# A change to a kernel

A Trainium2 kernel in raw Bass. Each change is traced through the code before it is run; then its result is given, and at the end why.

## The inputs

From the reference program:

~~~python
kernel_name = 'mk_xattn_ffn_d1_seqx_r4_e65c50'
~~~

The reference program's inputs, by name, type and shape:

~~~text
x: float32 [4, 512, 512]
fside_BxS2xS2_0: float32 [4, 512, 512]
ctx_1024: float32 [4, 512, 256]
L0_ffn_router_w: float32 [512, 8]
L0_ffn_gate_proj: float32 [8, 512, 256]
L0_ffn_up_proj: float32 [8, 512, 256]
L0_ffn_down_proj: float32 [8, 256, 512]
~~~

## The kernel

This version passes the check below. Parts that the changes do not touch are left out, as marked.

~~~python
from contextlib import ExitStack
from functools import partial
import concourse.bass as bass
from concourse import mybir
F32 = mybir.dt.float32
F16 = mybir.dt.float16
BF16 = mybir.dt.bfloat16
I32 = mybir.dt.int32
ALU = mybir.AluOpType
ACT = mybir.ActivationFunctionType
AX = mybir.AxisListType
P = 128
LN_EPS = 1e-5
EPS = 1e-6
QMAX = 127.0
ROUND = 12582912.0
X_SCALE = 256.0
A_SCALE = 16.0
C_SCALE = 1024.0
LEAST = 1e30
def in_order(text):
    return [(entry.rsplit(" ", 1)[0], int(entry.rsplit(" ", 1)[1])) for entry in text.split(", ")]
EARLY = 9
FIRST = 11
HALF = P // 2
MIXED_FROM = 15
FAR = 4096.0
SP_ORDER = in_order(
    "load x 0, load w1 0, load expert 0, load expert 1, load w2 0, load expert 2, load expert 3, load x again 0, "
    "load x 1, load expert 4, load expert 5, load w1 1, load expert 6, load expert 7, load expert 8, load x 2, "
    "load expert 9, load expert 10, load w1 2, load expert 11, load expert 12, load x 3, load expert 13, "
    "load expert 14, load expert 15, load expert 16, load w2 1, load w1 3, store x1 0, load expert 17, "
    "load expert 18, store tokens 0, load expert 19, load x again 1, load expert 20, load w2 2, load expert 21, "
    "store x1 1, load expert 22, load expert 23, load w2 3, load x again 2, store tokens 1, store x1 2, "
# ... lines 35 to 67 stand in the diff
    "w1 up 1, w1 scale row 1, w1 transposed 1, x transposed 1, high 9, high 10, normalise 1 2, high 11, high 12, "
    "w2 up 0, w2 transposed 0, w2 scale row 0, rows 1 2, a up 0, high 13, a transposed 0, silu 1, high 14, high 15, "
    "w1 up 2, w1 scale row 2, w1 transposed 2, x up 2, tokens 0, x transposed 2, normalise 1 3, high 16, rows 2 1, "
    "normalise 2 0, scores 0, high 17, high 18, tokens 1, a up 1, silu 2, rows 1 3, a transposed 1, w2 up 1, "
    "scores 1, w2 transposed 1, w2 scale row 1, high 19, high 20, x up 3, tokens 2, tokens 3, scores 2, rows 2 2, "
    "w1 up 3, scores 3, x transposed 3, w1 transposed 3, high 21, w1 scale row 3, high 22, high 23, w2 up 2, "
    "weigh 0, normalise 2 1, a up 2, w2 transposed 2, silu 3, a transposed 2, w2 scale row 2, tokens 4, tokens 5, "
    "x high 0, x high 1, rows 2 3, normalise 2 2, scores 4, x high 2, gate 0, a up 3, gate 1, a high 0, scores 5, "
    "w2 up 3, a transposed 3, w2 transposed 3, gate 2, w2 scale row 3, take y 0, a high 1, weigh 1, x high 3, "
    "x high 4, tokens 6, scores 6, tokens 7, scores 7, a high 2, gate 3, normalise 2 3, gate 4, a high 3, x high 5, "
    "x high 6, weigh 2, take y 1, take y 2, gate 5, x high 7, a high 4, gate 6, take y 3, a high 5, x high 8, "
    "gate 7, a high 6, take y 4, x high 9, x high 10, gate 8, gate 9, take y 5, take y 6, a high 7, a high 8, "
# ... lines 80 to 100 stand in the diff
    ("rows 2 inverse", 0): 18, ("w1 transposed", 1): 6, ("rows 1", 2): 6, ("product 2", 0): 8, ("sort step", 0): 5,
    ("sort step", 1): 3, ("sort step", 2): 3, ("sort step", 3): 3,
}
IN_STRIPS = {("x transposed", 0): 2, ("rows 2 inverse", 0): 4, ("product 2", 0): 2}
class Signals:
    def __init__(self, nc, ctx):
        self.nc, self.ctx, self.made = nc, ctx, {}
    def __call__(self, name):
        if name not in self.made:
            self.made[name] = self.ctx.enter_context(self.nc.semaphore(name))
        return self.made[name]
class Ring:
    def __init__(self, order, banks, filled, taken, uses, every_other=()):
        self.banks, self.filled, self.taken, self.first = banks, filled, taken, {}
        n = 0
        for stage, b in order:
            if stage in uses or (stage, b % 2) in every_other:
                self.first[stage, b] = n
                n += uses.get(stage, 1)
    def before(self, stage, u, b):
        return self.first[stage, b] + u
    def bank(self, n):
        return self.banks[n % len(self.banks)]
    def fill(self, pe, stage, u, b):
        n = self.before(stage, u, b)
        if n >= len(self.banks):
            pe.wait_ge(self.taken, n - len(self.banks) + 1)
# ... lines 128 to 138 left out
def block_kernel(nc, x, w1, w2, router_w, gate_w, up_w, down_w, out):
    B, T, D = x.shape
    O1 = w1.shape[1]
    I = w2.shape[2]
    E, _, F = gate_w.shape
# ... lines 144 to 147 left out
    NT = B * J
    N = B * T
    TOPK = 2
    MIXED = E
    WHOLE = (N * TOPK // HALF - MIXED) // 2
    TILES = WHOLE + MIXED
# ... lines 154 to 160 left out
    GROUPS = [(0, 1), (2,), (3,)]
# ... lines 162 to 167 left out
    tokens_dram = nc.dram_tensor("tokens", (N + P, D), F32).ap()
    with ExitStack() as ctx:
# ... lines 170 to 173 left out
        sem = Signals(nc, ctx)
# ... lines 175 to 188 left out
        scores = sb("scores", [P, NT, E], F32)
# ... lines 190 to 193 left out
        scatter_after = sb("scatter_after", [P, TILES], I32)
# ... lines 195 to 215 left out
        gap = sb("gap", [P, 2, J], F32)
# ... lines 217 to 223 left out
        table = sb("table", [P, 3, P], F16)
# ... lines 225 to 228 left out
        halves = sb("halves", [P, E], F32)
# ... lines 230 to 237 left out
        mixed_pad = sb("mixed_pad", [P, 3, MIXED], F32)
        mixed_at = sb("mixed_at", [P, 2, MIXED], I32)
# ... lines 240 to 250 left out
        columns = sb("columns", [P, 2, TILES], F32)
        unused, row_of_slot = columns[:, 0], columns[:, 1]
# ... lines 253 to 285 left out
        smooth = [tmp(f"smooth{k}", [P, 2, 2, n], F32) for k, n in enumerate(chunks)]
        rmax = tmp("rmax", [P, 2, 2, 2, J, 2], F32)
        scale = tmp("scale", [P, 2, 2, 2, J], F32)
# ... lines 289 to 319 left out
        for i in range(FIRST, TILES):
            act_order.append(("take y", i - 2))
# ... lines 322 to 325 left out
            pe_order += [("up first", i), ("a low", i - 1), ("up rest", i), ("take y", i - 1)]
            act_order += [("a high", i - 1), ("gate", i)]
            dve_order += [("a low", i - 1), ("up", i)]
        act_order += [("take y", TILES - 2), ("a high", TILES - 1), ("take y", TILES - 1)]
        dve_order.append(("a low", TILES - 1))
        pe_order += [("a low", TILES - 1), ("take y", TILES - 1)]
        ring_t = Ring(pe_order, banks(bank_t), sem("t_filled"), sem("t_taken"),
                      {"w1 columns": C, "x columns": C, "w2 columns": IC, "a columns": IC, "x low": 1})
        ring_x = Ring(pe_order, [bank_r[:, 0]], sem("x_row_filled"), sem("x_row_taken"),
                      {"rows 1": 1, "rows 2": 1, "w2 scale row": 1, "place": 1}, [("a low", 0)])
        ring_w = Ring(pe_order, [bank_r[:, 1]], sem("w_row_filled"), sem("w_row_taken"),
                      {"rows 1": 1, "rows 2": 1, "w1 scale row": 1, "sort": 1, "indices": 1, "mixed indices": 1}, [("a low", 1)])
        ring_q = Ring(pe_order, banks(bank_q), sem("q_filled"), sem("q_taken"),
                      {"x transposed": C, "w1 transposed": C, "a transposed": IC, "w2 transposed": IC,
                       "tokens": 2, "scores": 1, "take y": 1})
        ring_h = Ring(pe_order, banks(bank_h), sem("h_filled"), sem("h_taken"), {"product 1": J, "product 2": J, "up first": 1})
# ... lines 342 to 362 left out
        NUMBERS = 5 + B + 2 + 4 + 5 + 3
# ... lines 364 to 376 left out
        def _(sp):
# ... lines 378 to 396 left out
            def load_x_again(b):
                if b == 0:
                    sp.wait_ge(sem("pad_stored"), 16)
                else:
                    sp.wait_ge(sem(f"x1_stored{b - 1}"), 16)
                    sp.wait_ge(sem("xn2_ready"), upto(b - 1, J))
                    ring_q.done(sp, "tokens", 1, 2 * b - 1)
# ... lines 404 to 417 left out
            in_turn(sp_order, {"store pad": store_pad, "load x": load_x, "load w1": load_w1, "load w2": load_w2, "load x again": load_x_again,
                               "store x1": store_x1, "store tokens": store_tokens, "load expert": load_expert})
# ... lines 420 to 427 left out
        def _(pool):
# ... lines 429 to 461 left out
            iota(mixed_pad[:], [[MIXED_FROM * P, 3], [P, MIXED]], N + 1, 1)
# ... lines 463 to 474 left out
            first = NUMBERS - 3
            pool.wait_ge(sem("numbers"), first)
# ... lines 477 to 482 left out
            def deviation(which, b):
                v, r, s = mv[:, b % 2, which], rstd[:, b % 2, which], shift[:, b % 2, which]
                done = sem(f"rstd{which}")
                pool.wait_ge(sem(f"moments{which}"), upto(b, J))
# ... lines 487 to 494 left out
            def root(which, b):
                q, s = ratio[which][:, b % 2], smooth[which][:, b % 2, 1]
                done = sem(f"root{which}")
# ... lines 498 to 504 left out
            def smooth_w1(b):
                ring_w.emptied(pool, "rows 1", 0, b)
                for j in range(0, J, J // 2):
                    rows = w1_in[:, j:j + J // 2, 0:D]
                    pool.tensor_tensor(rows, rows, spread(row_s1[:], [P, J // 2, D], 1), ALU.mult).then_inc(sem("ws_ready"), 1)
            def smooth_w2(b):
                ring_w.emptied(pool, "rows 2", 0, b)
# ... lines 512 to 518 left out
            def gap_of(g):
                m = len(GROUPS[g])
                first = GROUPS[g][0] % 2
                pool.wait_ge(sem("mask_ready"), g + 1)
                pool.tensor_tensor(gap[:, 0:m], best[:, 0, 0:m], best[:, 1, 0:m], ALU.subtract).then_inc(sem("gap_made"), 1)
                pool.wait_ge(sem("gap_made"), g + 1)
                pool.wait_ge(sem("shift1"), GROUPS[g][-1] + 1)
                pool.tensor_tensor(gap[:, 0:m], gap[:, 0:m], rstd[:, first:first + m, 1], ALU.mult).then_inc(sem("gap_ready"), 1)
            def residual(b):
                pool.wait_ge(sem("x_again"), 16 * upto(b, 1))
                for j in range(J):
                    ring_h.emptied(pool, "product 2", j, b)
                    pool.tensor_tensor(x1[:, j], x1[:, j], xn2[:, j], ALU.add).then_inc(sem("x1_ready"), 1)
            started = []
            def gather(i):
                phase = phase_of[i]
                if phase not in started:
                    started.append(phase)
                    pool.wait_ge(sem("pad_stored"), 16)
                    pool.wait_ge(sem("lo_done"), 3 * E)
                    for b in PHASES[phase][3]:
                        pool.wait_ge(sem(f"tokens_stored{b}"), 16)
                    pool.wait_ge(sem("gather_ready"), phase + 1)
                before = xg_before(i)
                if before is not None:
                    ring_t.done(pool, "x low", 0, before)
                rows = tokens_dram[0:T * len(GROUPS[0])] if i < EARLY else tokens_dram
                pool.indirect_dma_start(out=xg(i), out_offset=None, in_=rows,
                                        in_offset=bass.IndirectOffsetOnAxis(ap=gather_at[:, i:i + 1], axis=0)
                                        ).then_inc(gathered(i), 16)
            def add_rows(i, half, rows, at):
                pool.indirect_dma_start(out=out, out_offset=bass.IndirectOffsetOnAxis(ap=at, axis=0), in_=rows, in_offset=None,
                                        compute_op=ALU.add).then_inc(sem(f"added{unit(i, half) % (4 * J)}"), 16)
            def scatter(i):
                phase = phase_of[i]
                if i == PHASES[phase][1]:
                    for b in PHASES[phase][3]:
                        pool.wait_ge(sem(f"x1_stored{b}"), 16)
                    pool.wait_ge(sem("scatter_ready"), phase + 1)
                if phase < 2:
                    before = pool.value_load(scatter_after[0:1, i:i + 1], min_val=1, max_val=1 + UNITS)
                    pool.wait_ge(sem("landed"), before)
                    hold(pool, i)
                elif i == MIXED_FROM:
                    pool.wait_ge(sem("landed"), 1 + MIXED_FROM)
                else:
                    k = i - MIXED_FROM
                    before = pool.value_load(own_after[0:1, k - 1:k], min_val=1, max_val=1 + UNITS)
                    pool.wait_ge(sem("landed"), before)
                    hold(pool, i)
                ring_q.emptied(pool, "take y", 0, i)
                add_rows(i, 0, y(i), scatter_at[:, i:i + 1] if phase < 2 else mixed_at[:, 1, i - MIXED_FROM:i - MIXED_FROM + 1])
            def scatter_over(i):
                k = i - MIXED_FROM
                before = pool.value_load(spill_after[0:1, k:k + 1], min_val=1, max_val=1 + UNITS)
                pool.wait_ge(sem("landed"), before)
                hold(pool, TILES + k)
                add_rows(i, 1, y(i)[0:HALF], mixed_at[0:HALF, 0, k:k + 1])
            in_turn(pool_order, {"gather": gather, "scatter": scatter, "scatter over": scatter_over, "deviation 1": partial(deviation, 0), "deviation 2": partial(deviation, 1),
                                 "root 1": partial(root, 0), "root 2": partial(root, 1), "smooth w1": smooth_w1,
                                 "smooth w2": smooth_w2, "gate times up": gate_times_up, "residual": residual, "gap": gap_of, "low": low})
        @block.vector
        def _(dve):
            def centre(_):
                dve.wait_ge(sem("means"), 1)
                dve.tensor_tensor(rwc[:], rw[:], spread(bank_h[:, 1, 0:E], [P, C, E], 1), ALU.subtract).then_inc(sem("centred"), 1)
            def moments(which, src, b):
                st, m = stats[:, b % 2, which], mv[:, b % 2, which]
# ... lines 587 to 598 left out
                for j in range(J):
                    dve.bn_aggr(m[:, j], st[:, j]).then_inc(sem(f"moments{which}"), 1)
# ... lines 601 to 617 left out
            def smoothing(which, b):
                dve.wait_ge(sem(f"root{which}"), upto(b, 3))
                dve.reciprocal(smooth[which][:, b % 2, 0], smooth[which][:, b % 2, 1]).then_inc(sem(f"smooth{which}"), 1)
            def row_scales(which, side, src, ready, cuts, b):
                done = sem(f"row_max{which}{side}")
                m, s = rmax[:, b % 2, which, side], scale[:, b % 2, which, side]
                for n in range(cuts):
                    rows = slice(n * J // cuts, (n + 1) * J // cuts)
                    dve.wait_ge(ready, upto(b, cuts, n))
                    dve.tensor_reduce(m[:, rows, 0], src[:, rows], AX.X, ALU.max, apply_absolute_value=True).then_inc(done, 1)
# ... lines 628 to 631 left out
            def smooth_x(b):
                row = ring_x.empty(dve, "rows 1", 0, b)
                for j in range(0, J, J // 2):
                    rows = xn[:, j:j + J // 2, 0:D]
                    dve.tensor_tensor(rows, rows, spread(row, [P, J // 2, D], 1), ALU.mult).then_inc(sem("xs_ready"), 1)
                dve.wait_ge(sem("xs_ready"), upto(b, 2))
                dve.sem_inc(ring_x.taken, 1)
            def smooth_a(b):
                row = ring_x.empty(dve, "rows 2", 0, b)
                dve.tensor_tensor(av[:, :, 0:I], av[:, :, 0:I], spread(row[:, 0:I], [P, J, I], 1), ALU.mult).then_inc(sem("as_ready"), 1)
                dve.wait_ge(sem("as_ready"), upto(b, 1))
                dve.sem_inc(ring_x.taken, 1)
            def take_transposed(b):
                if b > 0:
                    ring_h.done(dve, "product 1", J - 1, b - 1)
# ... lines 647 to 649 left out
            def product1(b):
                ring_w.emptied(dve, "w1 scale row", 0, b)
                if b > 0:
                    dve.wait_ge(sem("a_ready"), upto(b - 1, J // 2))
                for j in range(J):
                    bank = ring_h.empty(dve, "product 1", j, b)
                    dve.scalar_tensor_tensor(out=h[:, j], in0=bank, scalar=scale[:, b % 2, 0, 0, j:j + 1], in1=row_w1[:],
                                             op0=ALU.mult, op1=ALU.mult).then_inc(ring_h.taken, 1)
            def product2(b):
                ring_x.emptied(dve, "w2 scale row", 0, b)
                if b > 0:
                    dve.wait_ge(sem(f"tokens_stored{b - 1}"), 16)
                for j in range(J):
                    bank = ring_h.empty(dve, "product 2", j, b)
                    dve.scalar_tensor_tensor(out=xn2[:, j], in0=bank, scalar=scale[:, b % 2, 1, 0, j:j + 1], in1=row_w2[:],
# ... lines 665 to 668 left out
                ins.then_inc(sem("route"), 1)
                dve.wait_ge(sem("route"), steps[0])
            def members(g):
                return len(GROUPS[g]), slice(GROUPS[g][0] * J, (GROUPS[g][-1] + 1) * J)
            def choose(g):
                m, chunk = members(g)
                shape = [P, m, J, E]
                score = scores[:, chunk].rearrange("p (m j) e -> p m j e", j=J)
# ... lines 677 to 684 left out
                for b in GROUPS[g]:
                    ring_q.emptied(dve, "scores", 0, 2 * b + 1)
# ... lines 687 to 697 left out
            def after_sort(step):
                g = group_of[step // K]
                if step == K * (GROUPS[g][-1] + 1) - 1:
                    ring_w.done(dve, "sort", 0, g)
                else:
                    dve.wait_ge(sem("sorted"), step + 1 - g)
            def place(g):
                m, chunk = members(g)
                rank = ring_x.empty(dve, "place", 0, g)
                if g > 0:
                    ring_x.emptied(dve, "place", 0, g - 1)
# ... lines 709 to 718 left out
                ring_x.emptied(dve, "place", 0, g)
# ... lines 720 to 741 left out
            def add_to_table(g):
                bank = ring_w.empty(dve, "sort", 0, g)
                part = bank[:, 0:3 * P].rearrange("p (v l) -> p v l", v=3)
                if g == 0:
                    ins = dve.tensor_copy(table[:], part)
                else:
                    ring_w.emptied(dve, "sort", 0, g - 1)
                    if EARLY and g == 1:
                        ring_w.done(dve, "indices", 0, 0)
                    ins = dve.tensor_tensor(table[:], part, table[:], ALU.add)
                ins.then_inc(ring_w.taken, 1)
            def list_tiles(phase):
                group, start, n, _ = PHASES[phase]
                if phase > 0:
                    ring_w.done(dve, "indices", 0, phase - 1)
                ring_x.emptied(dve, "place", 0, group)
                then(dve.tensor_tensor(count[:], base[group + 1][:], expert_base[:], ALU.subtract))
                if phase > 0:
                    then(dve.tensor_scalar(count[:], count[:], 1.0 / HALF, 0.5 / HALF - 0.5, ALU.mult, ALU.add))
                    then(dve.tensor_scalar(halves[:], count[:], ROUND, ROUND, ALU.add, ALU.subtract))
                    then(dve.tensor_scalar(count[:], halves[:], 0.5, -0.25, ALU.mult, ALU.add))
                    then(dve.tensor_scalar(tiles_of[:, 2], count[:], ROUND, ROUND, ALU.add, ALU.subtract))
                    then(dve.tensor_tensor(tiles_of[:, 0], tiles_of[:, 2], tiles_of[:, 1], ALU.subtract))
                    then(dve.scalar_tensor_tensor(out=tiles_of[:, 3], in0=tiles_of[:, 2], scalar=-2.0, in1=halves[:],
# ... lines 766 to 782 left out
            def tiles_done(phase):
# ... lines 784 to 798 left out
            def mark_halves(_):
                last, odd, even = (ending[:, n:n + 1] for n in range(3))
                own = owners[:, 1]
                then(dve.tensor_tensor(last, slot_row[:], owned_sum[:, 2:3], ALU.is_equal))
                then(dve.tensor_tensor(odd, last, owned_sum[:, 3:4], ALU.mult))
                then(dve.tensor_tensor(even, last, odd, ALU.subtract))
                then(dve.tensor_scalar(own_onehot[:, 0], own, even, None, ALU.mult))
                then(dve.tensor_scalar(own_onehot[:, 1], own, odd, None, ALU.mult))
                for half in range(2):
                    then(dve.tensor_scalar(spill_onehot[:, half], free_at[:], low_at[:, half:half + 1], beyond[:], ALU.is_equal, ALU.mult))
                dve.tensor_tensor(low_onehot[:], spill_onehot[:, 0], own_onehot[:, 1], ALU.add).then_inc(sem("halves_listed"), 1)
            def mixed_turns(_):
                flag, turn = spill_turn[:, 0], spill_turn[:, 1]
                then(dve.tensor_scalar(flag, free_at[:], spilled[:], None, ALU.is_lt))
                then(dve.scalar_tensor_tensor(out=turn, in0=expert_number[:], scalar=2.0, in1=flag, op0=ALU.mult, op1=ALU.add))
                dve.tensor_scalar(own_after[:], turn, MIXED_FROM + 2.0, None, ALU.add).then_inc(sem("turns"), 1)
                dve.scalar_tensor_tensor(out=spill_after[:], in0=turn, scalar=float(MIXED_FROM), in1=flag, op0=ALU.add,
                                         op1=ALU.add).then_inc(sem("turns"), 1)
                dve.wait_ge(sem("turns"), 2)
            def mixed_indices(_):
                cols = slice(MIXED_FROM, MIXED_END)
                bank = ring_w.empty(dve, "mixed indices", 0, 0)
                mixed_out = sorted_out[:, 0:6, cols]
                dve.tensor_copy(mixed_out, bank[:, 0:6 * MIXED].rearrange("p (v t) -> p v t", v=6)).then_inc(ring_w.taken, 1)
                ring_w.emptied(dve, "mixed indices", 0, 0)
                token = mixed_out[:, 0:3]
                then(dve.scalar_tensor_tensor(out=mixed_pad[:], in0=token, scalar=0.0, in1=mixed_pad[:], op0=ALU.is_equal, op1=ALU.mult))
                then(dve.scalar_tensor_tensor(out=mixed_pad[:], in0=token, scalar=-1.0, in1=mixed_pad[:], op0=ALU.add, op1=ALU.add))
                dve.tensor_scalar(gather_at[:, cols], mixed_pad[:, 2], float(N), None, ALU.min).then_inc(sem("gather_ready"), 1)
                dve.tensor_copy(expert_at[:, cols], mixed_out[:, 5]).then_inc(sem("experts_known"), 1)
                dve.tensor_copy(mixed_at[:], mixed_pad[:, 0:2]).then_inc(sem("scatter_ready"), 1)
                then(dve.tensor_tensor(weight_sum[:, cols], mixed_out[:, 3], mixed_out[:, 4], ALU.add))
                dve.tensor_scalar(slot_weight[:, cols], weight_sum[:, cols], 1.0 / (C_SCALE * A_SCALE), None,
                                  ALU.mult).then_inc(sem("weights_ready"), 1)
            def indices(phase):
                _, start, n, _ = PHASES[phase]
                cols = slice(start, start + n)
                bank = ring_w.empty(dve, "indices", 0, phase)
                dve.tensor_copy(sorted_out[:, :, cols], bank[:, 0:7 * n].rearrange("p (v t) -> p v t", v=7)).then_inc(ring_w.taken, 1)
                ring_w.emptied(dve, "indices", 0, phase)
                token = sorted_out[:, 0, cols]
                then(dve.scalar_tensor_tensor(out=unused[:, cols], in0=token, scalar=0.0, in1=pad_row[:, cols], op0=ALU.is_equal,
                                              op1=ALU.mult))
                then(dve.scalar_tensor_tensor(out=row_of_slot[:, cols], in0=token, scalar=-1.0, in1=unused[:, cols], op0=ALU.add,
                                              op1=ALU.add))
                dve.tensor_scalar(gather_at[:, cols], row_of_slot[:, cols], float(N), None, ALU.min).then_inc(sem("gather_ready"), 1)
                dve.tensor_copy(expert_at[:, cols], sorted_out[:, 3, cols]).then_inc(sem("experts_known"), 1)
                then(dve.tensor_copy(scatter_at[:, cols], row_of_slot[:, cols]))
                then(dve.tensor_tensor(weight_sum[:, cols], sorted_out[:, 1, cols], sorted_out[:, 2, cols], ALU.add))
                dve.tensor_scalar(slot_weight[:, cols], weight_sum[:, cols], 1.0 / (C_SCALE * A_SCALE), None,
                                  ALU.mult).then_inc(sem("weights_ready"), 1)
            def ranges(phase):
                _, start, n, _ = PHASES[phase]
                cols = slice(start, start + n)
                first_last, batch = sorted_out[:, 5:7, cols], columns[:, :, cols]
                then(dve.tensor_scalar(batch, first_last, 1.0 / T, -0.5 - 0.5 / T, ALU.mult, ALU.add))
                then(dve.tensor_scalar(batch, batch, ROUND, ROUND, ALU.add, ALU.subtract))
                then(dve.tensor_scalar(sorted_out[:, 1:3, cols], first_last, 1.0 / J, -0.5 - 0.5 / J, ALU.mult, ALU.add))
                then(dve.tensor_scalar(sorted_out[:, 1:3, cols], sorted_out[:, 1:3, cols], ROUND, ROUND, ALU.add, ALU.subtract))
                then(dve.tensor_tensor(batch, batch, sorted_out[:, 1:3, cols], ALU.subtract))
                then(dve.scalar_tensor_tensor(out=batch, in0=batch, scalar=float(J), in1=first_last, op0=ALU.mult, op1=ALU.add))
                for at, m, least, units in (((0, EARLY, 0.0, 1.0),) if phase == 0 else
# ... lines 861 to 866 left out
                    then(dve.tensor_tensor(met, spread(columns[:, 1, tiles], shape, 2), spread(columns[:, 0, tiles], shape, 1), ALU.is_ge))
# ... lines 868 to 872 left out
                    if at == MIXED_END or phase == 0:
                        ins.then_inc(sem("scatter_ready"), 1)
                    else:
                        then(ins)
            def x_low(i):
                bank = ring_t.bank(ring_t.before("x low", 0, i))
                dve.wait_ge(sem("x_high"), i + 1)
                if i >= 2:
                    ring_h.done(dve, "up first", 0, i - 2)
# ... lines 882 to 884 left out
            def up(i):
                bank = ring_h.bank(ring_h.before("up first", 0, i))
# ... lines 887 to 889 left out
            def a_low(i):
# ... lines 891 to 893 left out
                if i >= 2:
                    ring_q.done(dve, "take y", 0, i - 2)
                dve.tensor_tensor(aT[i % 2][:, 1].rearrange("p c t -> p (c t)"), bank[:, 0:F],
                                  aT[i % 2][:, 0].rearrange("p c t -> p (c t)"), ALU.subtract).then_inc(ring.taken, 1)
            in_turn(dve_order,
                    {"centre": centre, "choose": choose, "place": place, "table": add_to_table, "list": list_tiles, **({"done": tiles_done} if EARLY else {}),
                     "halves": list_halves, "ranges": ranges, "mixed list": mark_halves, "mixed turns": mixed_turns, "mixed indices": mixed_indices,
                     "indices": indices, "x low": x_low, "up": up, "a low": a_low,
                     "moments 1": partial(moments, 0, x_in), "moments 2": partial(moments, 1, x1),
                     "w1 columns": partial(weight_columns, "w1 columns", 0), "w2 columns": partial(weight_columns, "w2 columns", 1),
                     "x columns": partial(row_columns, "x columns", 0), "a columns": partial(row_columns, "a columns", 1),
                     "x transposed": take_transposed, "smoothing 1": partial(smoothing, 0), "smoothing 2": partial(smoothing, 1),
                     "smooth x": smooth_x, "smooth a": smooth_a,
                     "x scales": partial(row_scales, 0, 0, xn, sem("xs_ready"), 2),
                     "w1 scales": partial(row_scales, 0, 1, w1_in, sem("ws_ready"), 2),
                     "a scales": partial(row_scales, 1, 0, av, sem("as_ready"), 1),
                     "w2 scales": partial(row_scales, 1, 1, w2_in, sem("ds_ready"), 1),
                     "product 1": product1, "product 2": product2})
        @block.scalar
        def _(act):
# ... lines 914 to 916 left out
            def normalise(which, src, dst, done, b):
                act.wait_ge(sem(f"shift{which}"), upto(b, 1))
                for j in range(J):
                    act.activation(dst[:, j, 0:D], src[:, j], ACT.Identity, bias=shift[:, b % 2, which, j:j + 1],
                                   scale=rstd[:, b % 2, which, j:j + 1]).then_inc(done, 1)
# ... lines 922 to 934 left out
            def scale_row(ring, stage, product, dst, b):
                if b > 0:
                    ring_h.emptied(act, product, J - 1, b - 1)
                take_row(ring, stage, b, dst)
            def scale_up(which, side, t, done, b):
                n = (D, I)[which]
                act.wait_ge(sem(f"inv{which}{side}"), upto(b, 1))
                for j in range(J):
                    ins = act.activation(t[:, j, 0:n], t[:, j, 0:n], ACT.Identity, bias=ROUND, scale=inv[:, b % 2, which, side, j:j + 1])
                ins.then_inc(done, 1)
            def take_transposed(stage, dst, product, b):
                if b > 0:
                    ring_h.done(act, product, J - 1, b - 1)
# ... lines 948 to 956 left out
            def silu(b):
                for j in range(0, J, 2):
                    ring_h.emptied(act, "product 1", j + 1, b)
                    act.activation(h[:, j:j + 2, 0:I], h[:, j:j + 2, 0:I], ACT.Silu).then_inc(sem("silu_done"), 1)
            def take_tokens(pair):
                for j in range(2):
                    n = 2 * pair + j
                    if n >= TOKEN_ROWS:
                        ring_q.done(act, "scores", 0, (n - TOKEN_ROWS) // 2)
                    bank = ring_q.empty(act, "tokens", j, pair)
                    act.activation(x1T[:, n % TOKEN_ROWS], bank, ACT.Copy).then_inc(ring_q.taken, 1)
            def take_scores(pair):
                bank = ring_q.empty(act, "scores", 0, pair)
                act.activation(scores[:, 2 * pair:2 * pair + 2], bank[:, 0:2 * WIDE * E].rearrange("p (j w e) -> p j w e", j=2, e=E)[:, :, 0],
                               ACT.Copy).then_inc(ring_q.taken, 1)
            def weigh(g):
# ... lines 973 to 975 left out
                act.activation(lean[:, 0:m], gap[:, 0:m], ACT.Tanh, scale=0.5).then_inc(sem("leaning"), 1)
                act.wait_ge(sem("leaning"), g + 1)
                for k in range(K):
                    act.activation(weight[:, 0:m, k], lean[:, 0:m], ACT.Identity, bias=0.5 * C_SCALE,
                                   scale=(0.5 - k) * C_SCALE).then_inc(sem("weights"), 1)
                act.wait_ge(sem("weights"), K * (g + 1))
                act.activation(values[:, 1, members], weight[:, 0:m], ACT.Copy).then_inc(sem("weighed"), 1)
            def x_high(i):
# ... lines 984 to 986 left out
                if i >= 2:
                    ring_h.done(act, "up first", 0, i - 2)
                act.activation(xT[i % 2][:, 0].rearrange("p c t -> p (c t)"), bank, ACT.Copy, scale=X_SCALE).then_inc(sem("x_high"), 1)
            def gate(i):
                bank = ring_h.empty(act, "up first", 0, i)
                if i >= 2:
                    ring_a[i % 2].done(act, "a low", 0, i - 2)
                act.activation(gated[i % 2][:], bank[:, 0:F], ACT.Silu, scale=1.0 / X_SCALE).then_inc(sem("gate_done"), 1)
            def a_high(i):
                bank = ring_a[i % 2].empty(act, "a low", 0, i)
                if i >= 2:
                    ring_q.done(act, "take y", 0, i - 2)
                act.activation(aT[i % 2][:, 0].rearrange("p c t -> p (c t)"), bank[:, 0:F], ACT.Copy).then_inc(sem("a_high"), 1)
            def take_y(i):
# ... lines 1001 to 1007 left out
                bank = ring_q.empty(act, "take y", 0, i)
                act.activation(y(i), bank, ACT.Identity, scale=slot_weight[:, i:i + 1]).then_inc(ring_q.taken, 1)
            in_turn(act_order,
                    {"normalise 1": normalise1, "normalise 2": normalise2,
                     "rows 1": partial(smoothing_row, "rows 1", "ws_ready", 2, row_s1[:]),
                     "rows 2": partial(smoothing_row, "rows 2", "ds_ready", 1, row_s2[:]),
                     "x up": partial(scale_up, 0, 0, xn, sem("xq_up")), "w1 up": partial(scale_up, 0, 1, w1_in, sem("wq_up")),
                     "a up": partial(scale_up, 1, 0, av, sem("aq_up")), "w2 up": partial(scale_up, 1, 1, w2_in, sem("dq_up")),
                     "x transposed": partial(take_transposed, "x transposed", xqT, "product 1"),
                     "w1 transposed": partial(take_transposed, "w1 transposed", wqT, "product 1"),
                     "a transposed": partial(take_transposed, "a transposed", aqT, "product 2"),
                     "w2 transposed": partial(take_transposed, "w2 transposed", dqT, "product 2"),
                     "w1 scale row": partial(scale_row, ring_w, "w1 scale row", "product 1", row_w1[:]),
                     "w2 scale row": partial(scale_row, ring_x, "w2 scale row", "product 2", row_w2[:]),
                     "silu": silu, "tokens": take_tokens, "scores": take_scores, "high": high,
                     "weigh": weigh, "x high": x_high, "gate": gate, "a high": a_high, "take y": take_y})
        @block.tensor
        def _(pe):
# ... lines 1026 to 1040 left out
            def w1_columns(b):
                for c in range(C):
                    bank = ring_t.fill(pe, "w1 columns", c, b)
                    if c == 0:
                        keep_busy(bank, "w1 columns", b)
# ... lines 1046 to 1061 left out
            def as_row(ring, stage, b, columns, fillers, ready, count):
# ... lines 1063 to 1065 left out
                for c in range(columns.shape[1]):
                    ins = pe.transpose(bank[:, c * P:(c + 1) * P], columns[:, c:c + 1].to_broadcast([P, P]), identf[:])
                ins.then_inc(ring.filled, 1)
            def smoothing_rows(stage, which, b):
                as_row(ring_w, stage, b, smooth[which][:, b % 2, 1], stage, sem(f"root{which}"), upto(b, 3))
                as_row(ring_x, stage, b, smooth[which][:, b % 2, 0], stage + " inverse", sem(f"smooth{which}"), upto(b, 1))
            def scale_row(ring, stage, which, b):
                as_row(ring, stage, b, scale[:, b % 2, which, 1], stage, sem(f"inv{which}1"), upto(b, 1))
            def product(stage, lhs, rhs, sources, b):
# ... lines 1075 to 1083 left out
            def tokens(pair):
                for j in range(2):
                    n = 2 * pair + j
                    bank = ring_q.fill(pe, "tokens", j, pair)
                    if j == 0:
                        keep_busy(bank, "tokens", pair)
# ... lines 1090 to 1093 left out
            def router(pair):
                pe.wait_ge(sem("centred"), 1)
                bank = ring_q.fill(pe, "scores", 0, pair)
                keep_busy(bank, "scores", pair)
                ring_q.emptied(pe, "tokens", 1, pair)
# ... lines 1099 to 1104 left out
            def rank(g):
                m = len(GROUPS[g]) * J
                bank = ring_x.fill(pe, "place", 0, g)
                rank = bank[:, 0:(m + 1) * E].rearrange("p (t e) -> p t e", e=E)
                keep_busy(bank, "place", g)
# ... lines 1110 to 1121 left out
            def sort(part, g):
                steps = K * len(GROUPS[g])
                bank = ring_w.fill(pe, "sort", 0, g) if part == 0 else ring_w.bank(ring_w.before("sort", 0, g))
                for n in range(steps - 1) if part == 0 else (steps - 1,):
                    step = K * GROUPS[g][0] + n
                    for _ in range(FILLERS.get(("sort step", step), 0)):
# ... lines 1128 to 1138 left out
            def compact(phase):
                group, start, n, _ = PHASES[phase]
                bank = ring_w.fill(pe, "indices", 0, phase)
                ring_w.emptied(pe, "sort", 0, group)
                pe.wait_ge(sem("tiles_listed"), phase + 1)
                tiles = tile_onehot[:, start:start + n]
                for v in range(3):
                    pe.matmul(bank[:, v * n:(v + 1) * n], table[:, v], tiles, start=True, stop=True)
                pe.matmul(bank[:, 3 * n:4 * n], expert_col[:].to_broadcast([P, P]), tiles, start=True, stop=True)
                pe.matmul(bank[:, 4 * n:5 * n], first_col[:].to_broadcast([P, P]), tiles, start=True, stop=True)
                for v, l in enumerate((0, P - 1)):
                    ins = pe.matmul(bank[:, (5 + v) * n:(6 + v) * n], table[:, 0, l:l + 1].to_broadcast([P, P]), tiles, start=True,
                                    stop=True)
                ins.then_inc(ring_w.filled, 1)
            def compact_halves(_):
                bank = ring_w.fill(pe, "mixed indices", 0, 0)
                ring_w.emptied(pe, "sort", 0, len(GROUPS) - 1)
                pe.wait_ge(sem("halves_listed"), 1)
                low, high = slice(0, HALF), slice(HALF, P)
                def pick(rows, start, n, pairs):
                    for k, (slots_of, onehots) in enumerate(pairs):
                        ins = pe.matmul(bank[rows, start * MIXED:(start + n) * MIXED], slots_of, onehots, start=(k == 0),
                                        stop=(k == len(pairs) - 1))
                    return ins
                def half_table(v):
                    return table[:, v, low], table[:, v, high]
# ... lines 1165 to 1187 left out
            def gate_up(half, i):
                n = ring_h.before("up first", 0, i)
                if half == 0:
# ... lines 1191 to 1193 left out
                    bank = ring_h.fill(pe, "up first", 0, i)
# ... lines 1195 to 1207 left out
            def transpose_a(i):
                ring = ring_a[i % 2]
                ring_h.emptied(pe, "up first", 0, i)
# ... lines 1211 to 1214 left out
            def down(i):
                ring_a[i % 2].emptied(pe, "a low", 0, i)
                bank = ring_q.fill(pe, "take y", 0, i)
# ... lines 1218 to 1228 left out
            in_turn(pe_order,
                    {"means": column_means, "w1 columns": w1_columns,
                     "x columns": partial(transposed, ring_t, "x columns", xn, C, sem("xn_ready"), J),
                     "w2 columns": partial(transposed, ring_t, "w2 columns", w2_in, IC, sem("w2_in"), 16),
                     "a columns": partial(transposed, ring_t, "a columns", av, IC, sem("a_ready"), J // 2),
# ... lines 1234 to 1237 left out
                     "rows 1": partial(smoothing_rows, "rows 1", 0), "rows 2": partial(smoothing_rows, "rows 2", 1),
                     "w1 scale row": partial(scale_row, ring_w, "w1 scale row", 0),
                     "w2 scale row": partial(scale_row, ring_x, "w2 scale row", 1),
                     "product 1": partial(product, "product 1", xqT, wqT, ("x transposed", "w1 transposed")),
                     "product 2": partial(product, "product 2", aqT, dqT, ("a transposed", "w2 transposed")),
                     "tokens": tokens, "scores": router,
                     "place": rank, "sort": partial(sort, 0), "table": partial(sort, 1), "indices": compact,
                     "mixed indices": compact_halves, "x low": transpose_x,
                     "up first": partial(gate_up, 0), "up rest": partial(gate_up, 1), "a low": transpose_a, "take y": down})
        part1.close()
_INS = ["x", "fside_BxS2xS2_0", "ctx_1024", "L0_ffn_router_w", "L0_ffn_gate_proj", "L0_ffn_up_proj", "L0_ffn_down_proj"]
def kernel(**inputs):
# ... lines 1250 to 1258 left out
    B, T, D = arrays["in_x"].shape
    E = arrays["in_L0_ffn_router_w"].shape[1]
# ... lines 1261 to 1265 left out
~~~

## The check

Each version is built for the chip and then run in the instruction-level simulator with its race detector on. The run must end, and the outputs must be finite and agree with the reference within bounds. A version can fail by a data race, a semaphore race, a deadlock, NaN or inf, wrong values, a read of memory that it has not written, or a refusal by the build. The simulator fills memory that was never written with NaN and refuses most reads of bytes that still belong to an earlier tile. The race detector takes semaphore waits and drains, with what follows from them, as order. Queue order serves between TensorE's matmuls and transposes, except in the row-tile case below; on another engine it does not order a compute instruction's write after an earlier compute instruction's read, whatever the distance. It also counts as data races, when nothing orders them, two engines on one PSUM bank and 32-partition quadrant, reads included; two matmuls from different row tiles of one tiling mode into one bank and quadrant; and two Pool instructions in which different Q7 cores both read or both write the same 16 partitions, the cores being counted from each operand's start partition. A wait on an engine's compute instruction covers its earlier compute instructions. Most reads of SBUF or PSUM bytes last written under another tensor's name are refused, padding included.

## Change 1, to the kernel above

~~~diff
--- before.py
+++ after.py
@@ -35,33 +35,34 @@
     "store tokens 2, load x again 3, store tokens 3, store x1 3")
 POOL_ORDER = in_order(
     "deviation 1 0, low 0, root 1 0, smooth w1 0, low 1, low 2, low 3, deviation 1 1, low 4, gate times up 0, low 5, "
-    "root 1 1, root 2 0, smooth w1 1, low 6, low 7, low 8, smooth w2 0, deviation 1 2, low 9, low 10, low 11, "
-    "low 12, root 1 2, smooth w1 2, low 13, deviation 1 3, gate times up 1, residual 0, root 2 1, low 14, low 15, "
-    "deviation 2 0, smooth w2 1, root 1 3, low 16, low 17, low 18, smooth w1 3, gate times up 2, residual 1, "
-    "root 2 2, low 19, low 20, smooth w2 2, deviation 2 1, gap 0, low 21, low 22, low 23, gate times up 3, gather 0, "
-    "residual 2, gather 1, root 2 3, gather 2, deviation 2 2, gather 3, gather 4, smooth w2 3, gather 5, gap 1, "
-    "residual 3, deviation 2 3, scatter 0, gather 6, gather 7, gap 2, scatter 1, gather 8, scatter 2, gather 9, "
-    "gather 10, gather 11, scatter 3, gather 12, scatter 4, gather 13, scatter 5, gather 14, scatter 6, gather 15, "
-    "scatter 7, scatter 8, gather 16, scatter 9, gather 17, scatter 10, scatter 11, gather 18, scatter 12, gather 19, "
-    "scatter 13, gather 20, scatter 14, gather 21, scatter 15, scatter over 15, gather 22, scatter 16, scatter over "
-    "16, gather 23, scatter 17, scatter over 17, gather 24, scatter 18, scatter over 18, gather 25, scatter 19, "
-    "scatter over 19, gather 26, scatter 20, scatter over 20, gather 27, scatter 21, scatter over 21, gather 28, "
-    "scatter 22, scatter over 22, gather 29, scatter 23, gather 30, scatter 24, gather 31, scatter 25, gather 32, "
-    "scatter 26, gather 33, scatter 27, gather 34, scatter 28, gather 35, scatter 29, scatter 30, scatter 31, scatter "
-    "32, scatter 33, scatter 34, scatter 35")
+    "root 1 1, root 2 0, smooth w1 1, low 6, low 7, low 8, smooth w2 0, deviation 1 2, low 9, low 10, low 11, low 12, "
+    "root 1 2, smooth w1 2, low 13, deviation 1 3, gate times up 1, residual 0, root 2 1, low 14, low 15, deviation 2 "
+    "0, smooth w2 1, root 1 3, low 16, low 17, low 18, smooth w1 3, gate times up 2, residual 1, root 2 2, low 19, "
+    "low 20, smooth w2 2, deviation 2 1, gap 0, low 21, low 22, low 23, gate times up 3, gather 0, residual 2, gather "
+    "1, root 2 3, gather 2, deviation 2 2, gather 3, gather 4, smooth w2 3, gather 5, gap 1, residual 3, deviation 2 "
+    "3, scatter 0, gather 6, gather 7, gap 2, scatter 1, gather 8, scatter 2, gather 9, gather 10, gather 11, scatter "
+    "3, gather 12, scatter 4, gather 13, scatter 5, gather 14, scatter 6, scatter 7, scatter 8, gather 15, scatter 9, "
+    "gather 16, scatter 10, gather 17, scatter 11, gather 18, scatter 12, gather 19, scatter 13, gather 20, scatter "
+    "14, gather 21, scatter 15, scatter over 15, gather 22, scatter 16, scatter over 16, gather 23, scatter 17, "
+    "scatter over 17, gather 24, scatter 18, scatter over 18, gather 25, scatter 19, scatter over 19, gather 26, "
+    "scatter 20, scatter over 20, gather 27, scatter 21, scatter over 21, gather 28, scatter 22, scatter over 22, "
+    "gather 29, scatter 23, gather 30, scatter 24, gather 31, scatter 25, gather 32, scatter 26, gather 33, scatter "
+    "27, gather 34, scatter 28, gather 35, scatter 29, scatter 30, scatter 31, scatter 32, scatter 33, scatter 34, "
+    "scatter 35")
 DVE_ORDER = in_order(
-    "moments 1 0, w1 columns 0, x columns 0, smoothing 1 0, centre 0, smooth x 0, x scales 0, w1 scales 0, x transposed 0, moments 1 1, "
-    "w2 columns 0, product 1 0, x columns 1, w1 columns 1, a columns 0, smoothing 1 1, smooth x 1, x scales 1, "
-    "w1 scales 1, smoothing 2 0, moments 1 2, smooth a 0, a scales 0, w2 scales 0, product 1 1, w1 columns 2, "
-    "x columns 2, smoothing 1 2, moments 1 3, smooth x 2, w1 scales 2, product 2 0, x scales 2, a columns 1, "
-    "w2 columns 1, moments 2 0, smoothing 2 1, w1 columns 3, x columns 3, smooth a 1, a scales 1, smoothing 1 3, "
-    "product 1 2, w2 scales 1, smooth x 3, x scales 3, product 2 1, a columns 2, w2 columns 2, w1 scales 3, "
-    "smoothing 2 2, moments 2 1, smooth a 2, a scales 2, choose 0, w2 scales 2, product 1 3, place 0, list 0, "
-    "table 0, indices 0, product 2 2, w2 columns 3, a columns 3, done 0, moments 2 2, smoothing 2 3, x low 0, "
-    "x low 1, smooth a 3, a scales 3, up 0, x low 2, w2 scales 3, up 1, a low 0, ranges 0, choose 1, up 2, product 2 3, "
-    "a low 1, x low 3, x low 4, moments 2 3, place 1, choose 2, table 1, up 3, a low 2, up 4, a low 3, x low 5, "
+    "moments 1 0, w1 columns 0, x columns 0, smoothing 1 0, centre 0, smooth x 0, x scales 0, w1 scales 0, x "
+    "transposed 0, moments 1 1, w2 columns 0, product 1 0, x columns 1, w1 columns 1, a columns 0, smoothing 1 1, "
+    "smooth x 1, x scales 1, w1 scales 1, smoothing 2 0, moments 1 2, smooth a 0, a scales 0, w2 scales 0, product 1 "
+    "1, w1 columns 2, x columns 2, smoothing 1 2, moments 1 3, smooth x 2, w1 scales 2, product 2 0, x scales 2, a "
+    "columns 1, w2 columns 1, moments 2 0, smoothing 2 1, w1 columns 3, x columns 3, smooth a 1, a scales 1, "
+    "smoothing 1 3, product 1 2, w2 scales 1, smooth x 3, x scales 3, product 2 1, a columns 2, w2 columns 2, w1 "
+    "scales 3, smoothing 2 2, moments 2 1, smooth a 2, a scales 2, choose 0, w2 scales 2, product 1 3, place 0, list "
+    "0, table 0, indices 0, product 2 2, w2 columns 3, a columns 3, done 0, moments 2 2, smoothing 2 3, x low 0, x "
+    "low 1, smooth a 3, a scales 3, up 0, x low 2, w2 scales 3, up 1, a low 0, choose 1, up 2, product 2 3, a low 1, "
+    "x low 3, x low 4, ranges 0, moments 2 3, place 1, choose 2, table 1, up 3, a low 2, up 4, a low 3, x low 5, "
     "place 2, x low 6, up 5, table 2, list 1, x low 7, indices 1, up 6, a low 4, a low 5, up 7, a low 6, x low 8, "
-    "x low 9, x low 10, up 8, ranges 1, up 9, a low 7, halves 0, a low 8, mixed list 0, up 10, a low 9, mixed indices 0, mixed turns 0")
+    "halves 0, x low 9, x low 10, up 8, mixed list 0, up 9, a low 7, mixed indices 0, a low 8, up 10, ranges 1, a low "
+    "9, mixed turns 0")
 ACT_ORDER = in_order(
     "normalise 1 0, high 0, high 1, rows 1 0, high 2, high 3, x up 0, w1 up 0, w1 transposed 0, "
     "w1 scale row 0, high 4, normalise 1 1, silu 0, high 5, rows 1 1, high 6, high 7, high 8, rows 2 0, x up 1, "
@@ -80,21 +81,20 @@
     "gate 10, a high 9, take y 7, take y 8")
 PE_ORDER = in_order(
     "w1 columns 0, x columns 0, means 0, rows 1 0, w2 columns 0, x transposed 0, w1 scale row 0, w1 transposed 0, "
-    "product 1 0, x columns 1, w1 columns 1, a columns 0, rows 1 1, rows 2 0, w1 scale row 1, w1 transposed 1, "
-    "x transposed 1, product 1 1, w1 columns 2, x columns 2, w2 transposed 0, w2 scale row 0, rows 1 2, "
-    "a transposed 0, product 2 0, w1 scale row 2, w1 transposed 2, a columns 1, w2 columns 1, tokens 0, "
-    "x transposed 2, w1 columns 3, rows 2 1, x columns 3, scores 0, tokens 1, product 1 2, rows 1 3, a transposed 1, "
-    "scores 1, w2 transposed 1, w2 scale row 1, product 2 1, a columns 2, w2 columns 2, tokens 2, tokens 3, "
-    "scores 2, rows 2 2, scores 3, x transposed 3, w1 transposed 3, w1 scale row 3, product 1 3, place 0, "
-    "w2 transposed 2, sort 0, table 0, a transposed 2, w2 scale row 2, indices 0, w2 columns 3, product 2 2, "
-    "tokens 4, a columns 3, tokens 5, scores 4, x low 0, scores 5, x low 1, rows 2 3, up first 0, up rest 0, "
-    "x low 2, up first 1, up rest 1, x low 3, a low 0, up first 2, up rest 2, a transposed 3, w2 scale row 3, "
-    "w2 transposed 3, a low 1, take y 0, product 2 3, place 1, x low 4, tokens 6, up first 3, up rest 3, scores 6, "
-    "tokens 7, x low 5, a low 2, scores 7, sort 1, up first 4, table 1, up rest 4, take y 1, a low 3, place 2, "
-    "x low 6, take y 2, x low 7, up first 5, up rest 5, a low 4, sort 2, take y 3, table 2, up first 6, up rest 6, "
-    "indices 1, x low 8, a low 5, up first 7, up rest 7, take y 4, a low 6, take y 5, x low 9, up first 8, "
-    "up rest 8, x low 10, a low 7, up first 9, up rest 9, take y 6, a low 8, up first 10, up rest 10, a low 9, "
-    "take y 7, take y 8, mixed indices 0, x low 11, take y 9")
+    "product 1 0, x columns 1, w1 columns 1, a columns 0, rows 1 1, rows 2 0, w1 scale row 1, w1 transposed 1, x "
+    "transposed 1, product 1 1, w1 columns 2, x columns 2, w2 transposed 0, w2 scale row 0, rows 1 2, a transposed 0, "
+    "product 2 0, w1 scale row 2, w1 transposed 2, a columns 1, w2 columns 1, tokens 0, x transposed 2, w1 columns 3, "
+    "rows 2 1, x columns 3, scores 0, tokens 1, product 1 2, rows 1 3, a transposed 1, scores 1, w2 transposed 1, w2 "
+    "scale row 1, product 2 1, a columns 2, w2 columns 2, tokens 2, tokens 3, scores 2, rows 2 2, scores 3, x "
+    "transposed 3, w1 transposed 3, w1 scale row 3, product 1 3, place 0, w2 transposed 2, sort 0, table 0, a "
+    "transposed 2, w2 scale row 2, indices 0, w2 columns 3, product 2 2, tokens 4, a columns 3, tokens 5, scores 4, x "
+    "low 0, scores 5, x low 1, rows 2 3, up first 0, up rest 0, x low 2, up first 1, up rest 1, x low 3, a low 0, up "
+    "first 2, up rest 2, a transposed 3, w2 scale row 3, w2 transposed 3, a low 1, take y 0, product 2 3, place 1, x "
+    "low 4, tokens 6, up first 3, up rest 3, scores 6, tokens 7, x low 5, a low 2, scores 7, sort 1, up first 4, "
+    "table 1, up rest 4, take y 1, a low 3, place 2, x low 6, take y 2, x low 7, up first 5, up rest 5, a low 4, sort "
+    "2, take y 3, table 2, up first 6, up rest 6, indices 1, x low 8, a low 5, up first 7, up rest 7, take y 4, a low "
+    "6, take y 5, x low 9, up first 8, up rest 8, x low 10, a low 7, up first 9, up rest 9, take y 6, mixed indices "
+    "0, a low 8, up first 10, up rest 10, a low 9, take y 7, take y 8, x low 11, take y 9")
 X_ON_VECTOR = 1
 FILLERS = {
     ("w1 columns", 0): 9, ("x columns", 0): 4, ("rows 1", 0): 2, ("x transposed", 0): 30, ("rows 1", 1): 3,
~~~

### Trace

1. Hunks in the diff's order.
 - `POOL_ORDER`: rewrapped. "gather 15" moves from after scatter 6 to after scatter 8, gather 16 stays just after it with scatter 9 between, and gather 17 now stands before scatter 11. Touches the xg slots, `gather_ready`, `scatter_ready`, `landed`.
 - `DVE_ORDER`: "ranges 0" moves from after "a low 0" to after "x low 4". "halves 0" moves up to after "x low 8", "mixed list 0" to after "up 8", "mixed indices 0" to after "a low 7". "ranges 1" moves from after "up 8" to after "up 10". Touches `sorted_out`, `columns`, `scatter_after`, `mixed_at`, `scatter_ready`, the `ring_w` bank.
 - `PE_ORDER`: "mixed indices 0" moves from after "take y 8" to after "take y 6", ahead of "a low 8". Touches `ring_w`, which is `bank_r[:, 1]`.

2. Sizes. The orders name tiles 0 to 35 and "scatter over" 15 to 22, so TILES = 36 and MIXED = 8. From `TILES = WHOLE + MIXED`, WHOLE = 28. The mixed tiles are 15 to 22, and MIXED_END is 23 by the width of `mixed_out`. `PHASES` is left out, but `gather` and `scatter` use phases 0, 1 and 2. Phase 0 is tiles 0 to 8, since `(0, EARLY, 0.0, 1.0)` starts at 0 with EARLY = 9. `mixed_at` has 8 columns indexed by `i - MIXED_FROM`, so phase 2 is tiles 15 to 22 and phase 1 starts at tile 9.

3. Does `ring_w` still agree between engines? Its numbers come from `pe_order`: a low 7 is n, mixed indices n+1, a low 9 n+2. DVE takes a low 7, then mixed indices, then a low 9, which is the same order. There is one bank, so `fill` for mixed indices waits for the taking of a low 7, and a low 9 waits for the taking of mixed indices. The numbering closes.

4. Can the new placement deadlock? PE at mixed indices waits on `halves_listed`, from DVE "mixed list 0". Before that DVE needs x low 9, x low 10 and up 8. PE issues x low 10 and up rest 8 earlier than mixed indices. The fill also needs DVE a low 7, which follows DVE up 9, and PE up rest 9 is earlier as well. DVE a low 7 waits `ring_q.done(..., "take y", 0, 5)`, earlier on PE. DVE a low 8 waits for take y 6, also earlier. ACT's order is unchanged, and its a high 7 needs only PE's a low 7. No cycle in the printed lines.

5. Moved "ranges 0": it must raise `scatter_ready` to 1 before scatter 0. Pool reaches scatter 0 after "deviation 2 3", which waits for `moments1` at batch 3. DVE "moments 2 3" stands right after "ranges 0". Its inputs come from "indices 0", long before, and "indices 1" works on later columns. The wait for 1 can be met by nothing else, since the next increments come after "indices 1". This closes.

6. `sorted_out` over the mixed columns: "indices 1" must come before "mixed indices", and it does. If phase 1's columns span the mixed ones, "ranges 1" now overwrites rows 1:3 after `mixed_indices` has used them. `mixed_indices` reads token rows 0:3, weights 3 and 4 and expert row 5 within itself, copying results to `mixed_pad`, `slot_weight` and `expert_at`. Later users take those copies. No value is lost on the printed lines. The temporary behind `met` and the body of `list_halves` are left out.

7. `gather_ready`: increments come from indices 0, indices 1, mixed indices, in that order before and after. Waits of `phase + 1` give 1, 2, 3. Gather 9 waits 2 and gather 15 waits 3. Both close.

8. `scatter_ready`: who brings each count? `ranges` increments it with `if at == MIXED_END or phase == 0: ins.then_inc(sem("scatter_ready"), 1)`, and `mixed_indices` with `dve.tensor_copy(mixed_at[:], mixed_pad[:, 0:2]).then_inc(sem("scatter_ready"), 1)`. Pool waits `pool.wait_ge(sem("scatter_ready"), phase + 1)` at the first tile of each phase.
 Before: ranges 0 makes 1, ranges 1 makes 2, mixed indices makes 3. Scatter 9 waits 2 and thus follows ranges 1.
 After: ranges 0 makes 1, mixed indices makes 2, ranges 1 makes 3. Scatter 9 still waits 2, which mixed indices now supplies, ahead of a low 8, up 10 and ranges 1 on DVE.

9. What does scatter 9 read next? `before = pool.value_load(scatter_after[0:1, i:i + 1], ...)` with i = 9. The writer stands in left-out lines 868-872, but `ranges` is the producer announced by `scatter_ready` for phases below 2: of the scatter buffers `indices` writes only `scatter_at`, and `mixed_turns` writes `own_after` and `spill_after`. `met` is computed from `columns[:, :, tiles]`, which ranges 1 itself fills as tile ranges. So column 9 of `scatter_after` is written by ranges 1, after the increment that releases Pool.

10. Does some other wait order Pool after ranges 1 anyway? Before scatter 9 Pool has scatter 8 and gather 15.
 - Scatter 8: `ring_q.emptied(pool, "take y", 0, 8)` needs ACT take y 8, PE down 8, and DVE a low 8. DVE a low 8 is ahead of up 10 and ranges 1.
 - PE before take y 8 also issues a low 9, whose transposes need ACT gate 9 and DVE up 9, and whose `ring_w` fill needs mixed indices taken. None waits on ranges 1.
 - Gather 15: `gather_ready` 3 is raised by mixed indices. `xg_before(15)` is left out. Only an x low past 11 would come after take y 9 on PE and so after DVE a low 9. Pool issues gathers 9, 10 and 11 before scatter 3, so the slots run many tiles ahead, and a dependence on x low 12 or later is unlikely. In the passing order gather 15 stood before scatter 7.
 - The waits `x1_stored` and `landed` do not reach ranges 1: `landed` is waited after the load, and for earlier tiles it concerns earlier scatters.
 - `ring_q.emptied` for take y 9, which would imply DVE a low 9 and hence ranges 1, stands after the `value_load`.
 So nothing printed orders the load after the write.

11. Tiles 10 to 14: they have no `scatter_ready` wait, but they follow scatter 9's `take y` 9 wait, which goes through DVE a low 9, after ranges 1. They are ordered. Scatter 15 waits 3, later than both producers. The exposed access is tile 9's.

12. Is this a semaphore race? Both increments come from DVE in a fixed order, so the wait for 2 is always met by the same one. The count is deterministic, only the meaning is wrong. The detector sees a DVE write and a Pool read of `scatter_after` with no order between them. If the read runs first in time it would also find unwritten bytes, or a bad count for `landed`. The missing order holds on every schedule, while reading too soon depends on timing, since a low 9, take y 7 and take y 8 stand between.

13. Weighing: ring order, deadlock and ranges 0 close. The swap of ranges 1 and mixed indices breaks the counted meaning of `scatter_ready`, and Pool's load for tile 9 loses its order. The forecast is a data race on `scatter_after`, with an unwritten read as the second possibility.

Verdict before the run: it fails with a data race (chance of passing: 6 in 100).

### Result

The version failed with a data race.

~~~text
RaceCondition: Single-core race (core 0)
READ(scatter_after) without proper synchronization with prior op WRITE(scatter_after) which is DVE instruction #480, but this READ is only synchronized with DVE instructions through #467.
Prior Instruction I-2336 : DVE TensorScalarPtr wait:S[route]>=154 out=[dt.int32@scatter_after_set+9:[[36, 128], [1, 6]]] in=[dt.float32@weight_sum_set+9:[[36, 128], [1, 6]], 0, 10] op0=AluOpType.max reverse0=False op1=AluOpType.add reverse1=False apply_transpose=False is_tensor_scalar_addr=False is_scalar_tensor_tensor=False is_tensor_tensor_scan=False negate_second_output=False  update:S[route]++1
Current Instruction I-769 :  PL TensorLoad wait:S[scatter_ready]>=2 out=[R[Pool_tmp_load_scatter_after_768]] in=[dt.int32@scatter_after_set+9:[[36, 1], [1, 1]]] 
~~~

## Trying a fix

Steps 8 to 10 found it: count 2 now comes from mixed indices. DVE #480 writes `scatter_after` columns 9 to 14, Pool I-769 loads column 9 after `scatter_ready` 2, synchronized only through #467. Phase 1 must wait for 3, which keeps every moved order.

~~~diff
--- before.py
+++ after.py
@@ -555,5 +555,5 @@
                     for b in PHASES[phase][3]:
                         pool.wait_ge(sem(f"x1_stored{b}"), 16)
-                    pool.wait_ge(sem("scatter_ready"), phase + 1)
+                    pool.wait_ge(sem("scatter_ready"), 3 if phase else 1)
                 if phase < 2:
                     before = pool.value_load(scatter_after[0:1, i:i + 1], min_val=1, max_val=1 + UNITS)
~~~

Count 3 is raised by the last instruction of ranges 1, which follows #480 on DVE, so the load of column 9 is ordered. Phase 2 already waited for 3. A deadlock would need up 10 to depend on scatter 9, and in the printed orders gate 10 precedes take y 7. The left-out bodies, and buffers that ranges 1 shares with the mixed lists, remain the risk of a hidden second fault. Chance of passing: 90 in 100.

The patched version passed the check.

The run confirms that a wait for 3 orders scatter 9's load after ranges 1; the patched version was not run on a chip. It cures the fault: ranges 1 now gives count 3, and phase 2 waited for 3 already. No moved entry is given up, and the wait on mixed indices adds nothing, as DVE runs them earlier. "Phase 1 must wait for 3" is too strong: the `mixed_at` copy could raise its own semaphore. The forecast of no deadlock was read from printed orders, with bodies left out; that the patched version ends is shown by its run in the simulator.

## Why change 1 failed

The deciding rule comes from the code: `scatter_ready` is a count, so a wait is met by whichever producer brings the sum up to it, whatever that producer wrote. Before the change the DVE order gave the wait for 2 its meaning, with ranges 1 the second producer and `mixed indices 0` the third. Scatter 8's wait for take y 8 covered the write as well, since DVE ran a low 8 after ranges 1; the change moved ranges 1 behind a low 8, so that cover went too.

A chip is exposed too. The Trainium skill's big-picture page calls unsynced concurrent access by independent engines a real hazard. A stale count that is too low could let the accumulating scatter start before an earlier one has landed, and the DMA page says such additions can be lost. How often this happens was not measured.

The trace in hindsight. The forecast was right, and for the real cause. Steps 8 to 10 decided it.

Three steps contain false words. Step 1 says "gather 16 stays just after it with scatter 9 between": gather 16 moved from before scatter 9 to after it. Step 4 says "its a high 7 needs only PE's a low 7": `a_high` also waits `ring_q.done(act, "take y", 0, i - 2)`, which is take y 5. PE issues that earlier, so the conclusion of no deadlock stands.

Step 6 says that no value is lost, but `mixed_out` is `sorted_out[:, 0:6, cols]`: if phase 1's columns span the mixed ones, mixed indices now overwrites row 5 there before `ranges 1` reads rows 5:7. The patched version keeps this order and passed, so it did no harm to the check.

Step 9 placed the writer of `scatter_after` in left-out lines, and the message confirms it. Step 10 guessed at `xg_before(15)`. The bound #467 against #480 shows that no other wait reached the write.

To carry over. When an order list moves one of several producers that increment the same counting semaphore, recount which producer supplies each waited value, and check that a load placed before the consumer's later waits is still covered.
